# A change to a kernel

A Trainium2 kernel in raw Bass. Each change is traced through the code before it is run; then its result is given, and at the end why.

## The inputs

From the reference program:

~~~python
kernel_name = 'mk_conv_preact_d1_conv_nchw192_ee3bb5'
~~~

The reference program's inputs, by name, type and shape:

~~~text
x: float32 [8, 192, 128, 128]
L0_conv_Wi: float32 [64, 192]
L0_conv_bi: float32 [64]
L0_conv_W_ih: float32 [192, 64]
L0_conv_W_hh: float32 [192, 64]
L0_conv_b_ih: float32 [192]
L0_conv_b_hh: float32 [192]
L0_conv_Wo: float32 [192, 64]
L0_conv_bo: float32 [192]
~~~

## The kernel

This version passes the check below. Parts that the changes do not touch are left out, as marked.

~~~python
import concourse.bass as bass
from concourse import mybir
from contextlib import ExitStack
def gru_scan_2d_kernel(nc: bass.Bass, x, wi_t, bi, w_ih_t, w_hh_t, b_ih, b_hh, wo_t, bo,
                       avg_part, sel_low, sel_high_a, sel_high_b, out):
    fp32 = mybir.dt.float32
    ALU = mybir.AluOpType
    ACT = mybir.ActivationFunctionType
    B, C, HH, WW = x.shape
    D = wi_t.shape[1]
    P = 128
    EPS = 1e-5
    PX = HH * WW
    PAIRS = B // 2
    T = WW
    N2 = 2 * HH
    HALF = WW // 2
    TILE = 512
    ROWS = TILE // WW
    TILES = PX // TILE
    XW = 3 * TILE
    BW = 16
    NB = WW // BW
    CLOW = P
    CHIGH = C - CLOW
    SPART = C * PX // P
    CHUNK = 768
    CPI = SPART // CHUNK
    CHUNKS = 2 * CPI
    BNF = CHUNK // 2
    NSTAT = 2 * CPI
    PRO = SPART // XW
    N_WEIGHT_LOADS = 6 + 2 * (5 + 3 * 4)
    WSLOTS = 9
    PSLOTS = 4
    SXS = 6
    XPS = 3
    XFS = 3
    TSLOTS = 10
    assert 2 * CHUNKS == T and CHIGH == D == 64 and HH == WW == P
    x_px = x.rearrange("b c h w -> b c (h w)")
    out_px = out.rearrange("b c h w -> b c (h w)")
    x_flat = x.rearrange("b c h w -> b (c h w)").rearrange("b (p m) -> b p m", p=P)
    seq_next = nc.dram_tensor("seq_next", [P, NB, HH, BW], fp32).ap()
    hsum_last = [nc.dram_tensor(f"hsum_last{i}", [P, NB, HH, BW], fp32).ap() for i in range(2)]
    SIDE_BY_SIDE = T // 2
    S_GROUPS, S_MEANS, S_CHANNELS, S_DEVIATION, S_WEIGHTS, S_BIAS = (64, 65), 66, 67, 68, 69, 70
    PROJECT_FROM = 71
    project_at = {PROJECT_FROM + 7 * m // 4: m for m in range(TILES)}
    project_tile = [j if k == 0 else TILES - 1 - j for j in reversed(range(TILES // 2)) for k in range(2)]
    UNITS = 3 * TILES
    finish_tile_of = [j if k == 0 else TILES - 1 - j for j in range(TILES // 2) for k in range(2)]
    unit_at = {}
    for t in range(3, T):
        u = len(unit_at)
        if t < SIDE_BY_SIDE:
            free = t % 8 > 0
        else:
            free = t > S_BIAS and (t not in project_at or u % 3 != 1)
        if u < UNITS and free:
            unit_at[t] = u
    assert len(unit_at) == UNITS and max(project_at) + 2 < T
    unit_step = {u: t for t, u in unit_at.items()}
    N_ACT = sum(1 for t in unit_at if t < SIDE_BY_SIDE)
    N_DVE = UNITS - N_ACT
# ... lines 66 to 70 left out
    SQUARES = (64, 32, 16, 0)
# ... lines 72 to 74 left out
    def square_pieces(k):
        p = SQUARES[k]
        q = SQUARES[k - 1] if k else HH
        pieces = [(slice(p // BW, q // BW), slice(p, HH))]
        if k:
            pieces.append((slice(q // BW, NB), slice(p, q)))
        return pieces
    PIECES = sum(len(square_pieces(k)) for k in range(4))
    clear_at = {}
    for k, at in ((0, 101), (1, 117), (2, 124)):
        for blocks, rows in square_pieces(k):
            step = 2 if blocks.stop - blocks.start > 1 and (rows.stop - rows.start) <= 32 else 1
            for b in range(blocks.start, blocks.stop, step):
                clear_at[at] = (k, slice(b, min(b + step, blocks.stop)), rows)
                at += 1
    clear_after = [(slice(0, 1), slice(0, HH)), (slice(1, NB), slice(0, 16))]
    CLEARS = len(clear_at) + len(clear_after)
    ctx = ExitStack()
    with ctx:
        def sb(name, shape, dt=fp32):
            return ctx.enter_context(nc.sbuf_tensor(name, shape, dt))
        def sem(name):
            return ctx.enter_context(nc.semaphore(name))
        seq = sb("seq", [P, NB, HH, BW])
        hsum = sb("hsum", [P, NB, HH, BW])
        work = sb("work", [P, WSLOTS * XW])
        y = sb("y", [P, 2, TILE])
        bn = sb("bn", [P, 2, NSTAT * 6])
        h = sb("h", [P, 2, 2, N2])
        r = sb("r", [P, 2, N2])
        z = sb("z", [P, 2, N2])
        v = sb("v", [P, 2, N2])
        wi_low = sb("wi_low", [P, D])
        wi_high = sb("wi_high", [P, P])
        wa = sb("wa", [P, D])
        wb = sb("wb", [P, D])
        wc = sb("wc", [P, P])
        wh = sb("wh", [P, 3, D])
        wx = sb("wx", [P, 3, D])
        wo_a = sb("wo_a", [P, P])
        wo_b = sb("wo_b", [P, P])
        wo_c = sb("wo_c", [P, P])
        s_avg = sb("s_avg", [P, P])
        s_low = sb("s_low", [P, P])
# ... lines 119 to 131 left out
        xp = work[:, 0:XPS * XW].rearrange("p (s k n) -> p s k n", s=XPS, k=3)
        xf = work[:, XPS * XW:(XPS + XFS) * XW].rearrange("p (s k n) -> p s k n", s=XFS, k=3)
        at = (XPS + XFS) * XW
        hs = work[:, at:at + 4 * TILE].rearrange("p (s b r w) -> p s b r w", s=2, b=NB, r=2 * ROWS)
# ... lines 136 to 139 left out
        bank = [ctx.enter_context(nc.psum_tensor(f"bank{i}", [P, TILE], fp32)) for i in range(8)]
# ... lines 141 to 145 left out
        next_ps = bank[6]
        unit_ps = bank[7]
        stat_ps = bank[6]
        w_loaded = sem("w_loaded")
# ... lines 150 to 158 left out
        xp_loaded = [sem(f"xp_loaded{i}") for i in range(XPS)]
        xp_used = sem("xp_used")
        high_ready = sem("high_ready")
        staged = sem("staged")
        stage_stored = [sem(f"stage_stored{i}") for i in range(2)]
        seq_fetched = sem("seq_fetched")
        hsum_dumped = [sem(f"hsum_dumped{i}") for i in range(4)]
        hsum_cleared = sem("hsum_cleared")
        hs_loaded = [sem(f"hs_loaded{i}") for i in range(2)]
        xf_loaded = [sem(f"xf_loaded{i}") for i in range(XFS)]
        xf_stored = [sem(f"xf_stored{i}") for i in range(XFS)]
        unit_ready = sem("unit_ready")
        unit_biased = sem("unit_biased")
        unit_added = sem("unit_added")
        unit_finished = sem("unit_finished")
        xe_loaded = [sem(f"xe_loaded{i}") for i in range(TSLOTS)]
        xe_stored = [sem(f"xe_stored{i}") for i in range(TSLOTS)]
        fin_ready = sem("fin_ready")
        x_finished = sem("x_finished")
        stat_dve = sem("stat_dve")
        stat_pe = sem("stat_pe")
        stat_sd = sem("stat_sd")
        x_rn_ready = [sem(f"x_rn_ready{c}") for c in range(2)]
        x_z_ready = [sem(f"x_z_ready{c}") for c in range(2)]
        pre_r = [sem(f"pre_r{c}") for c in range(2)]
# ... lines 184 to 194 left out
        NSD = 17
        NSP = 3
        def state_before(g, t):
            return (T + 1) * g + t + 1
        def units_by_act(g, u):
            return N_ACT * (g - 1) + min(u, N_ACT)
        def units_by_dve(g, u):
            return N_DVE * (g - 1) + max(u - N_ACT, 0)
        def pair_of(view, c, t):
            j = t if t < HALF else T - 1 - t
            there_first = t < HALF
            if c == 0:
                block, k = 2 * j // BW, 2 * j % BW
                if there_first:
                    return view[:, block, :, k:k + 2]
                return view[:, block, :, k + 1:k - 1 if k else None:-1]
            if there_first:
                rows = view[:, :, 2 * j:2 * j + 2, :]
            else:
                rows = view[:, :, 2 * j + 1:2 * j - 1 if j else None:-1, :]
            return rows.rearrange("p b r w -> p r b w")
        def as_pair(buf, c):
            return buf.rearrange("p (s d) -> p s d", d=2) if c == 0 else buf.rearrange("p (d b w) -> p d b w", d=2, b=NB)
        def rows_of(i):
            first = ROWS * i
            if first < HALF:
                return slice(2 * first, 2 * (first + ROWS) - 1, 2)
            top = 2 * (T - 1 - first) + 1
            low = top - 2 * ROWS
            return slice(top, low if low >= 0 else None, -2)
        def rows_among_eight(i):
            return slice(0, 2 * ROWS - 1, 2) if ROWS * i < HALF else slice(2 * ROWS - 1, None, -2)
        def eight_rows(q):
            return slice(2 * ROWS * q, 2 * ROWS * (q + 1))
        def columns(rows, side):
            v = rows.rearrange("p b r (w s) -> p r b w s", s=2)
            return v[:, :, :, :, 0] if side == 0 else v[:, :, ::-1, ::-1, 1]
        def natural(ps, side):
            return ps.rearrange("p (r s b w) -> p r s b w", r=ROWS, s=2, b=NB)[:, :, side]
        def blocked(ps, side):
            return ps.rearrange("p (b r w s) -> p r b w s", b=NB, r=ROWS, s=2)[:, :, :, :, side]
        def half(tile, side):
            rows = tile.rearrange("p (r w) -> p r w", r=ROWS)
            rows = rows[:, :, 0:HALF] if side == 0 else rows[:, :, WW - 1:HALF - 1:-1]
            return rows.rearrange("p r (b w) -> p r b w", b=NB)
        LOW = slice(0, D)
        HIGH = slice(D, P)
        OUT_PARTS = ((0, 0, LOW, slice(0, D)), (0, 1, HIGH, slice(D, CLOW)), (1, 1, LOW, slice(0, D)),
# ... lines 243 to 245 left out
        def _(sp):
            def load_x(tile, pair, i, loaded):
                px = slice(i * TILE, (i + 1) * TILE)
                images = slice(2 * pair, 2 * pair + 2)
                sp.dma_start(tile[:, 0:2, :], x_px[images, 0:CLOW, px].rearrange("b c n -> c b n")).then_inc(loaded, 16)
                for k in range(2):
                    sp.dma_start(tile[k * D:(k + 1) * D, 2, :], x_px[2 * pair + k, CLOW:C, px]).then_inc(loaded, 16)
            def load_chunk(pair, n):
                k = CHUNKS * (pair - 1) + n
                if n >= SXS:
                    sp.wait_ge(sx_used, k - SXS + 1)
                elif pair == 1:
                    sp.wait_ge(x0_used, 3 * WSLOTS + XPS)
                else:
                    sp.wait_ge(xp_used, TILES * (pair - 1))
                src = x_flat[2 * pair + n % 2, :, n // 2 * CHUNK:(n // 2 + 1) * CHUNK]
                sp.dma_start(sx[:, k % SXS, :], src).then_inc(sx_loaded[k % SXS], 16)
            def load_next_x(pair, m):
                k = TILES * (pair - 1) + m
                if m < XPS:
                    sp.wait_ge(sx_used, CHUNKS * pair)
                else:
                    sp.wait_ge(xp_used, k - XPS + 1)
                load_x(xp[:, k % XPS], pair, project_tile[m], xp_loaded[k % XPS])
            def store_seq(pair, q):
                k = TILES // 2 * (pair - 1) + q
                sp.wait_ge(staged, 2 * (k + 1))
                rows = eight_rows(TILES // 2 - 1 - q)
                sp.dma_start(seq_next[:, :, rows, :], stage[:, k % 2]).then_inc(stage_stored[k % 2], 16)
            def fetch_seq(g, k):
                for c in range(2):
                    sp.wait_ge(x_z_ready[c], T * g + grown_at[k] + 1)
                stored = TILES // 2 * g + TILES // 2 - SQUARES[k] // (2 * ROWS)
                for a in range(2):
                    sp.wait_ge(stage_stored[a], 16 * ((stored + 1 - a) // 2))
                for blocks, rows in square_pieces(k):
                    sp.dma_start(seq[:, blocks, rows, :], seq_next[:, blocks, rows, :]).then_inc(seq_fetched, 16)
            def dump_hsum(g, k):
                for c in range(2):
                    sp.wait_ge(h_added[c], T * g + grown_at[k] + 1)
                for blocks, rows in square_pieces(k):
                    sp.dma_start(hsum_last[g % 2][:, blocks, rows, :], hsum[:, blocks, rows, :])\
                      .then_inc(hsum_dumped[k], 16)
            def load_hsum(g, q):
                k = TILES // 2 * (g - 1) + q
                if q == 0:
                    for a in range(4):
                        sp.wait_ge(hsum_dumped[a], 16 * len(square_pieces(a)) * g)
                if k >= 2:
                    sp.wait_ge(unit_ready, 6 * (k - 1))
                sp.dma_start(hs[:, k % 2], hsum_last[(g - 1) % 2][:, :, eight_rows(q), :]).then_inc(hs_loaded[k % 2], 16)
            def load_x_again(g, n):
                k = TILES * (g - 1) + n
                if k >= XFS:
                    sp.wait_ge(xf_stored[k % XFS], 96 * (k // XFS))
                i = finish_tile_of[n]
                px = slice(i * TILE, (i + 1) * TILE)
                for unit, a, lanes, channels in OUT_PARTS:
                    sp.dma_start(xf[lanes, k % XFS, unit, :], x_px[2 * (g - 1) + a, channels, px])\
                      .then_inc(xf_loaded[k % XFS], 16)
            def store_out(g, n):
                k = TILES * (g - 1) + n
                s = k % XFS
                sp.wait_ge(unit_added, units_by_act(g, 3 * (n + 1)))
                if units_by_dve(g, 3 * (n + 1)):
                    sp.wait_ge(unit_finished, units_by_dve(g, 3 * (n + 1)))
                i = finish_tile_of[n]
                px = slice(i * TILE, (i + 1) * TILE)
                for unit, a, lanes, channels in OUT_PARTS:
                    sp.dma_start(out_px[2 * (g - 1) + a, channels, px], xf[lanes, s, unit, :])\
                      .then_inc(xf_stored[s], 16)
            for j in range(PRO // 2):
# ... lines 318 to 330 left out
            for g in range(PAIRS):
                last, more = g > 0, g + 1 < PAIRS
                if more:
                    for n in range(4):
                        load_chunk(g + 1, n)
                if last:
                    dump_hsum(g - 1, 3)
                for t in range(-2, T):
                    if last and t in hsum_back_at:
                        load_hsum(g, hsum_back_at[t])
                    if last and t in out_at:
                        store_out(g, out_at[t])
                    if last and t in x_back_at:
                        load_x_again(g, x_back_at[t])
                    if more and 0 <= t < CHUNKS - 4:
                        load_chunk(g + 1, t + 4)
                    if more and t in x_next_at:
                        load_next_x(g + 1, x_next_at[t])
                    if more and t in seq_out_at:
                        store_seq(g + 1, seq_out_at[t])
                    if more and t in dump_at:
                        dump_hsum(g, dump_at[t])
                    if more and t in fetch_at:
                        fetch_seq(g, fetch_at[t])
                if more:
                    fetch_seq(g, 3)
            for i in range(TILES):
                s = i % TSLOTS
                if i < TSLOTS:
                    for c in range(2):
                        sp.wait_ge(x_z_ready[c], T * PAIRS)
                else:
                    sp.wait_ge(xe_stored[s], 48 * (i // TSLOTS))
                load_x(xe[:, s], PAIRS - 1, i, xe_loaded[s])
            for s in range(XFS):
                stored = TILES * (PAIRS - 1)
                sp.wait_ge(xf_stored[s], 96 * ((stored + XFS - 1 - s) // XFS))
        @block.gpsimd
        def _(pool):
            for weight in (wi_high, wo_a, wo_b):
                pool.memset(weight[:], 0.0)
            pool.memset(wo_c[:], 0.0).then_inc(w_zeroed, 1)
            for b in range(NB):
                pool.memset(hsum[:, b], 0.0).then_inc(hsum_cleared, 1)
            def clear(blocks, rows):
                pool.memset(hsum[:, blocks, rows, :], 0.0).then_inc(hsum_cleared, 1)
            def make_v(g, t, c):
                pool.wait_ge(z_ready[c], T * g + t + 1)
                pool.tensor_tensor(v[:, c, :], z[:, c, :], h[:, c, (t + 1) % 2, :], ALU.mult).then_inc(v_ready[c], 1)
            def add_h(g, t, c):
                pool.wait_ge(h_ready[c], state_before(g, t + 1))
                if T * g + t + c > 0:
                    pool.wait_ge(h_added[1 - c], T * g + t + c)
                px = pair_of(hsum, c, t)
                pool.tensor_tensor(px, px, as_pair(h[:, c, t % 2, :], c), ALU.add).then_inc(h_added[c], 1)
            def add_x(g, u):
                k = TILES * (g - 1) + u // 3
                biased = units_by_act(g, u) + 1
                pool.wait_ge(unit_biased, biased)
                pool.wait_ge(xf_loaded[k % XFS], 96 * (k // XFS + 1))
                to = xf[:, k % XFS, u % 3, :]
                pool.tensor_tensor(to, to, y[:, (biased - 1) % 2, :], ALU.add).then_inc(unit_added, 1)
            for g in range(PAIRS):
                if g > 0:
                    pool.wait_ge(hsum_dumped[3], 16 * len(square_pieces(3)) * g)
                    for blocks, rows in clear_after:
                        clear(blocks, rows)
                pool.wait_ge(hsum_cleared, NB + CLEARS * g)
                for t in range(T):
                    make_v(g, t, 0)
                    make_v(g, t, 1)
                    add_h(g, t, 0)
                    add_h(g, t, 1)
                    if g > 0 and t in unit_at and unit_at[t] < N_ACT:
                        add_x(g, unit_at[t])
                    if g + 1 < PAIRS and t in clear_at:
                        k, blocks, rows = clear_at[t]
                        pool.wait_ge(hsum_dumped[k], 16 * len(square_pieces(k)) * (g + 1))
                        clear(blocks, rows)
        @block.scalar
        def _(act):
            act.wait_ge(w_zeroed, 1)
            def load(dst, src):
                act.dma_start(dst, src).then_inc(w_loaded, 16)
            bo_col = bo.rearrange("(c o) -> c o", o=1)
            bi_col = bi.rearrange("(c o) -> c o", o=1)
            b_ih_col = b_ih.rearrange("(c o) -> c o", o=1)
# ... lines 418 to 424 left out
            for k in range(2):
                half = slice(k * D, (k + 1) * D)
                other = slice((1 - k) * D, (2 - k) * D)
                load(wi_high[half, other], wi_t[CLOW:C, :])
                load(wo_c[half, half], wo_t[:, CLOW:C])
                load((wo_a, wo_b)[k][half, :], wo_t[:, 0:CLOW])
                load(bi2[half, :], bi_col)
                load(bo_high[half, :], bo_col[CLOW:C, :])
                for gate in range(3):
                    of = slice(gate * D, (gate + 1) * D)
                    load(wx[half, gate, :], w_ih_t[:, of])
                    load(wh[half, gate, :], w_hh_t[:, of])
                    load(bih[half, gate:gate + 1], b_ih_col[of, :])
                    load(bhh[half, gate:gate + 1], b_hh_col[of, :])
            def deviation(g):
                act.wait_ge(stat_dve, NSD * g + 6)
                act.activation(sm[:, 1, :], sm[:, 0, :], ACT.Sqrt).then_inc(stat_sd, 1)
                act.preload_act_table(ACT.Sigmoid)
            def project_first():
                act.wait_ge(stat_dve, NSD)
                for i in range(TILES):
                    act.wait_ge(x0_used, i + 1)
                    ps = proj_ps[i % 2][:, :].rearrange("p (b r w) -> p b r w", b=NB, r=ROWS)
                    act.activation(seq[:, :, rows_of(i), :], ps, ACT.Identity, bias=bseq[:, 0:1])\
                       .then_inc(seq_written, 1)
            def project_next(pair, m):
                k = TILES * (pair - 1) + m
                s = k // 2 % 2
                act.wait_ge(xp_used, k + 1)
                if m % 2 == 0 and k >= 4:
                    act.wait_ge(stage_stored[s], 16 * (k // 4))
                ps = next_ps[:, :].rearrange("p (b r w) -> p b r w", b=NB, r=ROWS)
                act.activation(stage[:, s, :, rows_among_eight(project_tile[m]), :], ps, ACT.Identity,
                               bias=bseq[:, 0:1]).then_inc(staged, 1)
            def add_bias(g, u):
                k = units_by_act(g, u)
                act.wait_ge(unit_ready, UNITS * (g - 1) + u + 1)
                if k >= 2:
                    act.wait_ge(unit_added, k - 1)
                bias = bo_high if u % 3 == 2 else bo_low
                act.activation(y[:, k % 2, :], unit_ps[:, :], ACT.Identity, bias=bias[:, 0:1])\
                   .then_inc(unit_biased, 1)
            def gate_r(g, t, c):
                act.wait_ge(pre_r[c], T * g + t + 1)
                act.activation(r[:, c, :], rx_ps[c][:, 0:N2], ACT.Sigmoid, bias=brz[:, 0:1]).then_inc(r_ready[c], 1)
            def gate_z(g, t, c):
                act.wait_ge(pre_z[c], T * g + t + 1)
                act.activation(z[:, c, :], z_ps[c][:, 0:N2], ACT.Sigmoid, bias=brz[:, 1:2]).then_inc(z_ready[c], 1)
            def gate_n(g, t, c):
                act.wait_ge(t2_ready[c], T * g + t + 1)
                act.activation(hn_ps[c][:, 0:N2], r[:, c, :], ACT.Tanh, bias=bih[:, 2:3]).then_inc(n_ready[c], 1)
            def scan(g):
                for t in range(T):
                    gate_r(g, t, 0)
                    gate_z(g, t, 0)
                    gate_r(g, t, 1)
                    gate_n(g, t, 0)
                    gate_z(g, t, 1)
                    gate_n(g, t, 1)
                    if g > 0 and t in unit_at and unit_at[t] < N_ACT:
                        add_bias(g, unit_at[t])
                    if g + 1 < PAIRS and t == S_DEVIATION:
                        deviation(g + 1)
                    if g + 1 < PAIRS and t in project_at:
                        project_next(g + 1, project_at[t])
            def store_last(i):
                s = i % TSLOTS
                act.wait_ge(x_finished, i + 1)
                px = slice(i * TILE, (i + 1) * TILE)
                images = slice(2 * (PAIRS - 1), 2 * PAIRS)
                act.dma_start(out_px[images, 0:CLOW, px].rearrange("b c n -> c b n"), xe[:, s, 0:2, :])\
                   .then_inc(xe_stored[s], 16)
                for k in range(2):
                    act.dma_start(out_px[2 * (PAIRS - 1) + k, CLOW:C, px], xe[k * D:(k + 1) * D, s, 2, :])\
                       .then_inc(xe_stored[s], 16)
# ... lines 500 to 505 left out
            for s in range(TSLOTS):
                act.wait_ge(xe_stored[s], 48 * ((TILES + TSLOTS - 1 - s) // TSLOTS))
        @block.tensor
        def _(pe):
            pe.wait_ge(w_loaded, 16 * N_WEIGHT_LOADS)
            def group_means(g):
                pe.wait_ge(stat_dve, NSD * g + 2)
                pe.matmul(stat_ps[:, 0:2], s_avg[:, :], mv[:, :, 0], start=True, stop=True).then_inc(stat_pe, 1)
            def channel_stats(g):
                pe.wait_ge(stat_dve, NSD * g + 5)
                pe.matmul(stat_ps[:, 8:10], s_low[:, :], mv[:, 0, :], start=True, stop=True)
                pe.matmul(stat_ps[:, 10:12], s_low[:, :], mv[:, 1, :], start=True, stop=True)
                pe.matmul(stat_ps[:, 12:14], s_ha[:, :], mv[:, 0, :], start=True, stop=False)
                pe.matmul(stat_ps[:, 12:14], s_hb[:, :], mv[:, 1, :], start=False, stop=True).then_inc(stat_pe, 1)
            def mean_bias(g):
                pe.wait_ge(stat_dve, NSD * g + 13)
                pe.matmul(stat_ps[:, 16:17], wi_high[:, :], sm[:, 8, 2:3], start=True, stop=False,
                          skip_group_check=True)
                pe.matmul(stat_ps[HIGH, 16:17], wi_low[:, :], sm[:, 8, 0:1], start=False, stop=True,
                          skip_group_check=True)
                pe.matmul(stat_ps[LOW, 16:17], wi_low[:, :], sm[:, 8, 1:2], start=False, stop=True,
                          skip_group_check=True).then_inc(stat_pe, 1)
            def project_first():
                pe.wait_ge(stat_dve, NSD)
                for i in range(TILES):
# ... lines 531 to 538 left out
                    for side in range(2):
                        pe.matmul(blocked(ps, side)[HIGH], wa[:, :], half(x0[:, s, 0, :], side), start=False, stop=True,
                                  skip_group_check=True)
                        last = pe.matmul(blocked(ps, side)[LOW], wb[:, :], half(x0[:, s, 1, :], side), start=False,
                                         stop=True, skip_group_check=True)
                    last.then_inc(x0_used, 1)
            def project_high(pair, m, side):
                k = TILES * (pair - 1) + m
                tile = xp[:, k % XPS, 2, :]
                if side == 0:
                    pe.wait_ge(stat_dve, NSD * (pair + 1))
                    pe.wait_ge(xp_loaded[k % XPS], 48 * (k // XPS + 1))
                    if k > 0:
                        pe.wait_ge(staged, k)
                pe.matmul(blocked(next_ps[HIGH], side), wc[LOW, HIGH], half(tile[LOW], side), start=side == 0,
                          stop=False, skip_group_check=True)
                last = pe.matmul(blocked(next_ps[LOW], side), wc[HIGH, LOW], half(tile[HIGH], side), start=side == 0,
                                 stop=False, skip_group_check=True)
                if side == 1:
                    last.then_inc(high_ready, 1)
            def project_low(pair, m):
                k = TILES * (pair - 1) + m
                pe.wait_ge(high_ready, k + 1)
                for side in range(2):
                    pe.matmul(blocked(next_ps[HIGH], side), wa[:, :], half(xp[:, k % XPS, 0, :], side), start=False,
                              stop=True, skip_group_check=True)
                    last = pe.matmul(blocked(next_ps[LOW], side), wb[:, :], half(xp[:, k % XPS, 1, :], side),
                                     start=False, stop=True, skip_group_check=True)
                last.then_inc(xp_used, 1)
            def unit_begins(g, u):
                k = TILES // 2 * (g - 1) + u // 6
                pe.wait_ge(hs_loaded[k % 2], 16 * (k // 2 + 1))
                if units_by_act(g, u):
                    pe.wait_ge(unit_biased, units_by_act(g, u))
                if units_by_dve(g, u):
                    pe.wait_ge(unit_finished, units_by_dve(g, u))
            def sums(g, u, side):
                k = TILES // 2 * (g - 1) + u // 6
                return columns(hs[:, k % 2, :, rows_among_eight(finish_tile_of[u // 3]), :], side)
            def unit_half(g, u, side):
                if side == 0:
                    unit_begins(g, u)
                px = sums(g, u, side)
                if u % 3 == 1:
                    pe.matmul(natural(unit_ps[HIGH], side), wo_a[LOW, HIGH], px[LOW], start=side == 0, stop=True,
                              skip_group_check=True)
                    last = pe.matmul(natural(unit_ps[LOW], side), wo_b[HIGH, LOW], px[HIGH], start=side == 0,
                                     stop=True, skip_group_check=True)
                else:
                    wo = (wo_a, wo_b) if u % 3 == 0 else (wo_c, wo_c)
                    pe.matmul(natural(unit_ps[LOW], side), wo[0][LOW, LOW], px[LOW], start=side == 0, stop=True,
                              skip_group_check=True)
                    last = pe.matmul(natural(unit_ps[HIGH], side), wo[1][HIGH, HIGH], px[HIGH], start=side == 0,
                                     stop=True, skip_group_check=True)
                if side == 1:
                    last.then_inc(unit_ready, 1)
            def x_part(ps, gate, c, t, start):
                px = pair_of(seq, c, t)
                pe.matmul(as_pair(ps[LOW, :], c), wx[HIGH, gate, :], px[HIGH], start=start, stop=False,
                          skip_group_check=True)
                return pe.matmul(as_pair(ps[HIGH, :], c), wx[LOW, gate, :], px[LOW], start=start, stop=False,
                                 skip_group_check=True)
            def x_z(g, t, c):
                if T * g + t > 0:
                    pe.wait_ge(z_ready[c], T * g + t)
                x_part(z_ps[c][:, 0:N2], 1, c, t, True).then_inc(x_z_ready[c], 1)
            def x_r(g, t, c):
                if T * g + t > 0:
                    pe.wait_ge(t2_ready[c], T * g + t)
                x_part(rx_ps[c][:, 0:N2], 0, c, t, True)
            def x_n(g, t, c):
                x_part(rx_ps[c][:, N2:2 * N2], 2, c, t, False).then_inc(x_rn_ready[c], 1)
            def h_part(ps, gate, t, c, start):
                state = h[:, c, (t + 1) % 2, :]
                pe.matmul(ps[LOW, 0:N2], wh[LOW, gate, :], state[LOW], start=start, stop=True, skip_group_check=True)
                return pe.matmul(ps[HIGH, 0:N2], wh[HIGH, gate, :], state[HIGH], start=start, stop=True,
                                 skip_group_check=True)
            def h_r(g, t, c):
                pe.wait_ge(x_rn_ready[c], T * g + t + 1)
                pe.wait_ge(h_ready[c], state_before(g, t))
                h_part(rx_ps[c], 0, t, c, False).then_inc(pre_r[c], 1)
            def h_n(g, t, c):
                h_part(hn_ps[c], 2, t, c, True).then_inc(pre_n[c], 1)
            def h_z(g, t, c):
                pe.wait_ge(x_z_ready[c], T * g + t + 1)
                h_part(z_ps[c], 1, t, c, False).then_inc(pre_z[c], 1)
            def scan(g):
                if g == 0:
                    pe.wait_ge(seq_written, TILES)
                else:
                    pe.wait_ge(seq_fetched, 16 * PIECES * g)
                x_r(g, 0, 0)
                x_n(g, 0, 0)
                x_z(g, 0, 0)
                for t in range(T):
                    u = unit_at[t] if g > 0 and t in unit_at else None
                    m = project_at[t] if g + 1 < PAIRS and t in project_at else None
                    crossed = u is not None and u % 3 == 1
                    straight = u is not None and u % 3 != 1
                    h_r(g, t, 0)
                    x_r(g, t, 1)
                    h_n(g, t, 0)
                    x_n(g, t, 1)
                    h_z(g, t, 0)
                    x_z(g, t, 1)
                    h_r(g, t, 1)
                    if m is not None:
                        project_high(g + 1, m, 0)
                    if crossed:
                        unit_half(g, u, 0)
                    h_n(g, t, 1)
                    if m is not None:
                        project_high(g + 1, m, 1)
                    if crossed:
                        unit_half(g, u, 1)
                    if t + 1 < T:
                        x_r(g, t + 1, 0)
                    h_z(g, t, 1)
                    if t + 1 < T:
                        x_n(g, t + 1, 0)
                    if straight:
                        unit_half(g, u, 0)
                    if t + 1 < T:
                        x_z(g, t + 1, 0)
                    if straight:
                        unit_half(g, u, 1)
                    if m is not None:
                        project_low(g + 1, m)
                    if g + 1 < PAIRS:
                        if t == S_MEANS:
                            group_means(g + 1)
                        if t == S_CHANNELS:
                            channel_stats(g + 1)
                        if t == S_BIAS:
                            mean_bias(g + 1)
            def finish_last():
                for c in range(2):
                    pe.wait_ge(h_added[c], T * PAIRS)
                for i in range(TILES):
                    s = i % 2
                    if i >= 2:
                        pe.wait_ge(x_finished, i - 1)
                    for k, wo in enumerate((wo_a, wo_b, wo_c)):
                        for side in range(2):
                            last = pe.matmul(natural(fin_ps[s][k][:, :], side), wo[:, :],
                                             columns(hsum[:, :, rows_of(i), :], side), start=side == 0, stop=True,
                                             skip_group_check=True)
                    last.then_inc(fin_ready, 1)
            group_means(0)
            channel_stats(0)
# ... lines 689 to 695 left out
        def _(dve):
            def weights_prepared():
                dve.wait_ge(w_loaded, 16 * N_WEIGHT_LOADS)
                dve.tensor_tensor(brz[:, 0:2], bih[:, 0:2], bhh[:, 0:2], ALU.add).then_inc(w_ready, 1)
                dve.tensor_scalar(wo_a[:, :], wo_a[:, :], 0.25, None, ALU.mult).then_inc(w_ready, 1)
                dve.tensor_scalar(wo_b[:, :], wo_b[:, :], 0.25, None, ALU.mult).then_inc(w_ready, 1)
                dve.tensor_scalar(wo_c[:, :], wo_c[:, :], 0.25, None, ALU.mult).then_inc(w_ready, 1)
            def half_chunk_stats(pair, n, k):
                c = CHUNKS * (pair - 1) + n
                if k == 0:
                    dve.wait_ge(sx_loaded[c % SXS], 16 * (c // SXS + 1))
                to = 12 * (n // 2) + 6 * k
                ins = dve.bn_stats(bn[:, n % 2, to:to + 6], sx[:, c % SXS, k * BNF:(k + 1) * BNF])
                if k == 1:
                    ins.then_inc(sx_used, 1)
            def make_t1(g, t, c):
                k = T * g + t
                dve.wait_ge(r_ready[c], k + 1)
                dve.wait_ge(pre_n[c], k + 1)
                dve.scalar_tensor_tensor(out=r[:, c, :], in0=hn_ps[c][:, 0:N2], scalar=bhh[:, 2:3], in1=r[:, c, :],
                                         op0=ALU.add, op1=ALU.mult).then_inc(t1_ready[c], 1)
            def make_t2(g, t, c):
                dve.wait_ge(t1_ready[c], T * g + t + 1)
                dve.tensor_tensor(r[:, c, :], rx_ps[c][:, N2:2 * N2], r[:, c, :], ALU.add).then_inc(t2_ready[c], 1)
            def make_u(g, t, c):
                dve.wait_ge(n_ready[c], T * g + t + 1)
                dve.wait_ge(z_ready[c], T * g + t + 1)
                dve.scalar_tensor_tensor(out=hn_ps[c][:, N2:2 * N2], in0=z[:, c, :], scalar=1.0, in1=hn_ps[c][:, 0:N2],
                                         op0=ALU.subtract, op1=ALU.mult).then_inc(u_ready[c], 1)
            def make_h(g, t, c):
                k = T * g + t
                dve.wait_ge(u_ready[c], k + 1)
                dve.wait_ge(v_ready[c], k + 1)
                if k >= 2:
                    dve.wait_ge(h_added[c], k - 1)
                dve.tensor_tensor(h[:, c, t % 2, :], v[:, c, :], hn_ps[c][:, N2:2 * N2], ALU.subtract)\
                   .then_inc(h_ready[c], 1)
            def add_x(g, u):
                k = TILES * (g - 1) + u // 3
                of = u % 3
                dve.wait_ge(unit_ready, UNITS * (g - 1) + u + 1)
                dve.wait_ge(xf_loaded[k % XFS], 96 * (k // XFS + 1))
                to = xf[:, k % XFS, of, :]
                dve.scalar_tensor_tensor(out=to, in0=unit_ps[:, :], scalar=(bo_high if of == 2 else bo_low)[:, 0:1],
                                         in1=to, op0=ALU.add, op1=ALU.add).then_inc(unit_finished, 1)
            def scan(g):
                for c in range(2):
                    if g > 0:
                        dve.wait_ge(h_added[c], T * g)
                    dve.memset(h[:, c, 1, :], 0.0).then_inc(h_ready[c], 1)
                for t in range(T):
                    stats = g + 1 < PAIRS and t < CHUNKS
                    make_t1(g, t, 0)
                    make_t2(g, t, 0)
                    make_t1(g, t, 1)
                    make_u(g, t, 0)
                    make_t2(g, t, 1)
                    make_h(g, t, 0)
                    if stats:
                        half_chunk_stats(g + 1, t, 0)
                    make_u(g, t, 1)
                    make_h(g, t, 1)
                    if stats:
                        half_chunk_stats(g + 1, t, 1)
                    if g > 0 and t in unit_at and unit_at[t] >= N_ACT:
                        add_x(g, unit_at[t])
                    if g + 1 < PAIRS:
                        if t in S_GROUPS:
                            stats_of_groups(g + 1, S_GROUPS.index(t))
                        if t == S_MEANS:
                            mean_squares(g + 1)
                        if t == S_CHANNELS:
                            channel_variance(g + 1)
                        if t == S_WEIGHTS:
                            scaled_weights(g + 1)
                        if t == S_BIAS:
                            seq_bias(g + 1)
            def stat_done(g, k):
                dve.wait_ge(stat_dve, NSD * g + k)
            def stats_of_groups(g, a):
                if g > 0:
                    dve.wait_ge(sx_used, CHUNKS * g)
                dve.bn_aggr(mv[:, a, :], bn[:, a, :]).then_inc(stat_dve, 1)
            def mean_squares(g):
                stat_done(g, 2)
                dve.wait_ge(stat_pe, NSP * g + 1)
                dve.tensor_tensor(sm[:, 2, 0:2], mv[:, :, 0], stat_ps[:, 0:2], ALU.subtract).then_inc(stat_dve, 1)
                stat_done(g, 3)
                dve.tensor_tensor(sm[:, 3, 0:2], sm[:, 2, 0:2], sm[:, 2, 0:2], ALU.mult).then_inc(stat_dve, 1)
                stat_done(g, 4)
                dve.tensor_tensor(mv[:, :, 1], mv[:, :, 1], sm[:, 3, 0:2], ALU.add).then_inc(stat_dve, 1)
            def channel_variance(g):
                dve.wait_ge(stat_pe, NSP * g + 2)
                chan = stat_ps[:, 8:14].rearrange("p (i k) -> p i k", k=2)
                dve.tensor_scalar(sm[:, 0, :], chan[:, :, 1], EPS, None, ALU.add).then_inc(stat_dve, 1)
                dve.tensor_copy(sm[:, 4, :], chan[:, :, 0]).then_inc(stat_dve, 1)
            def scaled_weights(g):
# ... lines 793 to 798 left out
                stat_done(g, 10)
                dve.tensor_scalar(sm[:, 10, :], sm[:, 7, :], -0.5, 1.5, ALU.mult, ALU.add).then_inc(stat_dve, 1)
                stat_done(g, 11)
                dve.tensor_tensor(sm[:, 11, :], sm[:, 5, :], sm[:, 10, :], ALU.mult).then_inc(stat_dve, 1)
                stat_done(g, 12)
                dve.scalar_tensor_tensor(out=sm[:, 8, :], in0=sm[:, 4, :], scalar=-1.0, in1=sm[:, 11, :],
                                         op0=ALU.mult, op1=ALU.mult).then_inc(stat_dve, 1)
                dve.tensor_scalar(wa[:, :], wi_low[:, :], sm[:, 11, 0:1], None, ALU.mult).then_inc(stat_dve, 1)
                dve.tensor_scalar(wb[:, :], wi_low[:, :], sm[:, 11, 1:2], None, ALU.mult).then_inc(stat_dve, 1)
                dve.tensor_scalar(wc[:, :], wi_high[:, :], sm[:, 11, 2:3], None, ALU.mult).then_inc(stat_dve, 1)
            def seq_bias(g):
                dve.wait_ge(stat_pe, NSP * g + 3)
                dve.tensor_tensor(bseq[:, :], stat_ps[:, 16:17], bi2[:, :], ALU.add).then_inc(stat_dve, 1)
            def finish_last():
                for i in range(TILES):
                    s = i % TSLOTS
                    dve.wait_ge(fin_ready, i + 1)
                    dve.wait_ge(xe_loaded[s], 48 * (i // TSLOTS + 1))
                    for k in range(3):
                        ins = dve.scalar_tensor_tensor(
                            out=xe[:, s, k, :], in0=fin_ps[i % 2][k][:, :],
                            scalar=(bo_low if k < 2 else bo_high)[:, 0:1], in1=xe[:, s, k, :],
                            op0=ALU.add, op1=ALU.add)
                    ins.then_inc(x_finished, 1)
# ... lines 823 to 843 left out
def kernel(x, L0_conv_Wi, L0_conv_bi, L0_conv_W_ih, L0_conv_W_hh, L0_conv_b_ih, L0_conv_b_hh, L0_conv_Wo, L0_conv_bo):
# ... lines 845 to 872 left out
    args = [nc.dram_tensor(name, a.shape, mybir.dt.from_np(a.dtype), kind="ExternalInput").ap()
            for name, a in arrays.items()]
    out = nc.dram_tensor("out", arrays["x"].shape, mybir.dt.float32, kind="ExternalOutput").ap()
# ... lines 876 to 878 left out
~~~

## The check

Each version is built for the chip and then run in the instruction-level simulator with its race detector on. The run must end, and the outputs must be finite and agree with the reference within bounds. A version can fail by a data race, a semaphore race, a deadlock, NaN or inf, wrong values, a read of memory that it has not written, or a refusal by the build. The simulator fills memory that was never written with NaN and refuses most reads of bytes that still belong to an earlier tile. The race detector takes semaphore waits and drains, with what follows from them, as order. Queue order serves between TensorE's matmuls and transposes, except in the row-tile case below; on another engine it does not order a compute instruction's write after an earlier compute instruction's read, whatever the distance. It also counts as data races, when nothing orders them, two engines on one PSUM bank and 32-partition quadrant, reads included; two matmuls from different row tiles of one tiling mode into one bank and quadrant; and two Pool instructions in which different Q7 cores both read or both write the same 16 partitions, the cores being counted from each operand's start partition. A wait on an engine's compute instruction covers its earlier compute instructions. Most reads of SBUF or PSUM bytes last written under another tensor's name are refused, padding included.

## Change 1, to the kernel above

~~~diff
--- before.py
+++ after.py
@@ -42,6 +42,7 @@
     out_px = out.rearrange("b c h w -> b c (h w)")
     x_flat = x.rearrange("b c h w -> b (c h w)").rearrange("b (p m) -> b p m", p=P)
     seq_next = nc.dram_tensor("seq_next", [P, NB, HH, BW], fp32).ap()
+    ident_dram = nc.dram_tensor("ident_dram", [D, D], fp32).ap()
     hsum_last = [nc.dram_tensor(f"hsum_last{i}", [P, NB, HH, BW], fp32).ap() for i in range(2)]
     SIDE_BY_SIDE = T // 2
     S_GROUPS, S_MEANS, S_CHANNELS, S_DEVIATION, S_WEIGHTS, S_BIAS = (64, 65), 66, 67, 68, 69, 70
@@ -98,7 +99,7 @@
         seq = sb("seq", [P, NB, HH, BW])
         hsum = sb("hsum", [P, NB, HH, BW])
         work = sb("work", [P, WSLOTS * XW])
-        y = sb("y", [P, 2, TILE])
+        ident = sb("ident", [P, D])
         bn = sb("bn", [P, 2, NSTAT * 6])
         h = sb("h", [P, 2, 2, N2])
         r = sb("r", [P, 2, N2])
@@ -168,7 +169,10 @@
         xf_loaded = [sem(f"xf_loaded{i}") for i in range(XFS)]
         xf_stored = [sem(f"xf_stored{i}") for i in range(XFS)]
         unit_ready = sem("unit_ready")
-        unit_biased = sem("unit_biased")
+        unit_begun = sem("unit_begun")
+        ident_zeroed = sem("ident_zeroed")
+        ident_written = sem("ident_written")
+        ident_loaded = sem("ident_loaded")
         unit_added = sem("unit_added")
         unit_finished = sem("unit_finished")
         xe_loaded = [sem(f"xe_loaded{i}") for i in range(TSLOTS)]
@@ -301,6 +305,8 @@
                 i = finish_tile_of[n]
                 px = slice(i * TILE, (i + 1) * TILE)
                 for unit, a, lanes, channels in OUT_PARTS:
+                    if 3 * n + unit < N_ACT and unit != 1:
+                        lanes = HIGH if lanes == LOW else LOW
                     sp.dma_start(xf[lanes, k % XFS, unit, :], x_px[2 * (g - 1) + a, channels, px])\
                       .then_inc(xf_loaded[k % XFS], 16)
             def store_out(g, n):
@@ -370,6 +376,8 @@
             for weight in (wi_high, wo_a, wo_b):
                 pool.memset(weight[:], 0.0)
             pool.memset(wo_c[:], 0.0).then_inc(w_zeroed, 1)
+            pool.memset(ident[0:D, :], 0.0)
+            pool.memset(ident[D:P, :], 1.0).then_inc(ident_zeroed, 1)
             for b in range(NB):
                 pool.memset(hsum[:, b], 0.0).then_inc(hsum_cleared, 1)
             def clear(blocks, rows):
@@ -383,13 +391,6 @@
                     pool.wait_ge(h_added[1 - c], T * g + t + c)
                 px = pair_of(hsum, c, t)
                 pool.tensor_tensor(px, px, as_pair(h[:, c, t % 2, :], c), ALU.add).then_inc(h_added[c], 1)
-            def add_x(g, u):
-                k = TILES * (g - 1) + u // 3
-                biased = units_by_act(g, u) + 1
-                pool.wait_ge(unit_biased, biased)
-                pool.wait_ge(xf_loaded[k % XFS], 96 * (k // XFS + 1))
-                to = xf[:, k % XFS, u % 3, :]
-                pool.tensor_tensor(to, to, y[:, (biased - 1) % 2, :], ALU.add).then_inc(unit_added, 1)
             for g in range(PAIRS):
                 if g > 0:
                     pool.wait_ge(hsum_dumped[3], 16 * len(square_pieces(3)) * g)
@@ -401,8 +402,6 @@
                     make_v(g, t, 1)
                     add_h(g, t, 0)
                     add_h(g, t, 1)
-                    if g > 0 and t in unit_at and unit_at[t] < N_ACT:
-                        add_x(g, unit_at[t])
                     if g + 1 < PAIRS and t in clear_at:
                         k, blocks, rows = clear_at[t]
                         pool.wait_ge(hsum_dumped[k], 16 * len(square_pieces(k)) * (g + 1))
@@ -436,6 +435,14 @@
                     load(wh[half, gate, :], w_hh_t[:, of])
                     load(bih[half, gate:gate + 1], b_ih_col[of, :])
                     load(bhh[half, gate:gate + 1], b_hh_col[of, :])
+            act.wait_ge(ident_zeroed, 1)
+            act.dma_start(ident_dram, ident[LOW, :]).then_inc(ident_written, 16)
+            act.wait_ge(ident_written, 16)
+            diagonal = ident_dram.rearrange("a b -> (a b)")[0:D * D:D + 1].rearrange("(a o) -> a o", o=1)
+            act.dma_start(diagonal, ident[HIGH, 0:1]).then_inc(ident_written, 16)
+            act.wait_ge(ident_written, 32)
+            for lanes in (LOW, HIGH):
+                act.dma_start(ident[lanes, :], ident_dram).then_inc(ident_loaded, 16)
             def deviation(g):
                 act.wait_ge(stat_dve, NSD * g + 6)
                 act.activation(sm[:, 1, :], sm[:, 0, :], ACT.Sqrt).then_inc(stat_sd, 1)
@@ -457,13 +464,11 @@
                 act.activation(stage[:, s, :, rows_among_eight(project_tile[m]), :], ps, ACT.Identity,
                                bias=bseq[:, 0:1]).then_inc(staged, 1)
             def add_bias(g, u):
-                k = units_by_act(g, u)
+                k = TILES * (g - 1) + u // 3
                 act.wait_ge(unit_ready, UNITS * (g - 1) + u + 1)
-                if k >= 2:
-                    act.wait_ge(unit_added, k - 1)
                 bias = bo_high if u % 3 == 2 else bo_low
-                act.activation(y[:, k % 2, :], unit_ps[:, :], ACT.Identity, bias=bias[:, 0:1])\
-                   .then_inc(unit_biased, 1)
+                act.activation(xf[:, k % XFS, u % 3, :], unit_ps[:, :], ACT.Identity, bias=bias[:, 0:1])\
+                   .then_inc(unit_added, 1)
             def gate_r(g, t, c):
                 act.wait_ge(pre_r[c], T * g + t + 1)
                 act.activation(r[:, c, :], rx_ps[c][:, 0:N2], ACT.Sigmoid, bias=brz[:, 0:1]).then_inc(r_ready[c], 1)
@@ -569,29 +574,54 @@
                 k = TILES // 2 * (g - 1) + u // 6
                 pe.wait_ge(hs_loaded[k % 2], 16 * (k // 2 + 1))
                 if units_by_act(g, u):
-                    pe.wait_ge(unit_biased, units_by_act(g, u))
+                    pe.wait_ge(unit_added, units_by_act(g, u))
                 if units_by_dve(g, u):
                     pe.wait_ge(unit_finished, units_by_dve(g, u))
             def sums(g, u, side):
                 k = TILES // 2 * (g - 1) + u // 6
                 return columns(hs[:, k % 2, :, rows_among_eight(finish_tile_of[u // 3]), :], side)
-            def unit_half(g, u, side):
+            def crossed_half(g, u, side):
                 if side == 0:
                     unit_begins(g, u)
-                px = sums(g, u, side)
                 if u % 3 == 1:
-                    pe.matmul(natural(unit_ps[HIGH], side), wo_a[LOW, HIGH], px[LOW], start=side == 0, stop=True,
+                    px = sums(g, u, side)
+                    pe.matmul(natural(unit_ps[HIGH], side), wo_a[LOW, HIGH], px[LOW], start=side == 0,
+                              stop=u >= N_ACT, skip_group_check=True)
+                    last = pe.matmul(natural(unit_ps[LOW], side), wo_b[HIGH, LOW], px[HIGH], start=side == 0,
+                                     stop=u >= N_ACT, skip_group_check=True)
+                else:
+                    px = unit_x(g, u, side)
+                    pe.matmul(natural(unit_ps[HIGH], side), ident[LOW, :], px[LOW], start=side == 0, stop=False,
                               skip_group_check=True)
-                    last = pe.matmul(natural(unit_ps[LOW], side), wo_b[HIGH, LOW], px[HIGH], start=side == 0,
-                                     stop=True, skip_group_check=True)
+                    last = pe.matmul(natural(unit_ps[LOW], side), ident[HIGH, :], px[HIGH], start=side == 0,
+                                     stop=False, skip_group_check=True)
+                if side == 1:
+                    last.then_inc(unit_ready if u >= N_ACT else unit_begun, 1)
+            def straight_half(g, u, side):
+                first = u >= N_ACT
+                if side == 0:
+                    if first:
+                        unit_begins(g, u)
+                    else:
+                        pe.wait_ge(unit_begun, units_by_act(g, u) + 1)
+                if u % 3 == 1:
+                    px = unit_x(g, u, side)
+                    weights = (ident, ident)
+                    columns_of = (slice(0, D), slice(0, D))
                 else:
-                    wo = (wo_a, wo_b) if u % 3 == 0 else (wo_c, wo_c)
-                    pe.matmul(natural(unit_ps[LOW], side), wo[0][LOW, LOW], px[LOW], start=side == 0, stop=True,
-                              skip_group_check=True)
-                    last = pe.matmul(natural(unit_ps[HIGH], side), wo[1][HIGH, HIGH], px[HIGH], start=side == 0,
-                                     stop=True, skip_group_check=True)
+                    px = sums(g, u, side)
+                    weights = (wo_a, wo_b) if u % 3 == 0 else (wo_c, wo_c)
+                    columns_of = (LOW, HIGH)
+                pe.matmul(natural(unit_ps[LOW], side), weights[0][LOW, columns_of[0]], px[LOW],
+                          start=first and side == 0, stop=True, skip_group_check=True)
+                last = pe.matmul(natural(unit_ps[HIGH], side), weights[1][HIGH, columns_of[1]], px[HIGH],
+                                 start=first and side == 0, stop=True, skip_group_check=True)
                 if side == 1:
                     last.then_inc(unit_ready, 1)
+            def unit_x(g, u, side):
+                k = TILES * (g - 1) + u // 3
+                pe.wait_ge(xf_loaded[k % XFS], 96 * (k // XFS + 1))
+                return natural(xf[:, k % XFS, u % 3, :], side)
             def x_part(ps, gate, c, t, start):
                 px = pair_of(seq, c, t)
                 pe.matmul(as_pair(ps[LOW, :], c), wx[HIGH, gate, :], px[HIGH], start=start, stop=False,
@@ -625,6 +655,7 @@
             def scan(g):
                 if g == 0:
                     pe.wait_ge(seq_written, TILES)
+                    pe.wait_ge(ident_loaded, 32)
                 else:
                     pe.wait_ge(seq_fetched, 16 * PIECES * g)
                 x_r(g, 0, 0)
@@ -633,8 +664,8 @@
                 for t in range(T):
                     u = unit_at[t] if g > 0 and t in unit_at else None
                     m = project_at[t] if g + 1 < PAIRS and t in project_at else None
-                    crossed = u is not None and u % 3 == 1
-                    straight = u is not None and u % 3 != 1
+                    crossed = u is not None and (u < N_ACT or u % 3 == 1)
+                    straight = u is not None and (u < N_ACT or u % 3 != 1)
                     h_r(g, t, 0)
                     x_r(g, t, 1)
                     h_n(g, t, 0)
@@ -645,23 +676,23 @@
                     if m is not None:
                         project_high(g + 1, m, 0)
                     if crossed:
-                        unit_half(g, u, 0)
+                        crossed_half(g, u, 0)
                     h_n(g, t, 1)
                     if m is not None:
                         project_high(g + 1, m, 1)
                     if crossed:
-                        unit_half(g, u, 1)
+                        crossed_half(g, u, 1)
                     if t + 1 < T:
                         x_r(g, t + 1, 0)
                     h_z(g, t, 1)
                     if t + 1 < T:
                         x_n(g, t + 1, 0)
                     if straight:
-                        unit_half(g, u, 0)
+                        straight_half(g, u, 0)
                     if t + 1 < T:
                         x_z(g, t + 1, 0)
                     if straight:
-                        unit_half(g, u, 1)
+                        straight_half(g, u, 1)
                     if m is not None:
                         project_low(g + 1, m)
                     if g + 1 < PAIRS:
~~~

### Trace

1. The diff, hunk by hunk.
- DRAM: new `ident_dram` [64, 64].
- SBUF: `y` (4 KiB per partition) goes, `ident` [128, 64] (256 B) comes.
- Semaphores: `unit_biased` goes; `unit_begun`, `ident_zeroed`, `ident_written`, `ident_loaded` come.
- `load_x_again`: swaps the lanes of units 0 and 2 when `3 * n + unit < N_ACT`.
- Pool: two half-height memsets of `ident`; `add_x` and its call removed.
- Scalar queue: builds the identity through DRAM.
- `add_bias`: writes `xf` directly and increments `unit_added`.
- PE: `unit_half` becomes `crossed_half` and `straight_half`, plus `unit_x`; bank 7; `scan` waits on `ident_loaded`, and units below N_ACT run both halves.

2. Constants. TILES = 16384/512 = 32 and UNITS = 96. For t in 3..63 with t % 8 > 0 there are 5 + 7·7 = 54 steps, so N_ACT = 54 and N_DVE = 42. Since 54 = 3·18, tiles 0 to 17 are wholly ACT's and no tile is mixed.

3. Identity values. Both memsets precede `ident_zeroed`. The first DMA sends zeros from `ident[LOW, :]`, and `wait_ge(ident_written, 16)` closes it. The diagonal slice 0:4096:65 has 64 elements, the last at 63·65 = 4095, in bounds; its source `ident[HIGH, 0:1]` is 64 ones. The wait for 32 precedes both loads back, so the overwrite of `ident` follows both reads. PE waits `ident_loaded` 32 from two DMAs. The values are right. Whether the builder dislikes the strided [64, 1] destination is not shown; an element-wise descriptor is slow but legal.

4. Pool neighbours of the new memsets. The queue is now:
`pool.memset(wo_c[:], 0.0).then_inc(w_zeroed, 1)`
`pool.memset(ident[0:D, :], 0.0)`
`pool.memset(ident[D:P, :], 1.0).then_inc(ident_zeroed, 1)`
`pool.memset(hsum[:, b], 0.0)`
Does any pair use different Q7 cores on one group of 16 partitions? The check counts cores from each operand's start partition. For `wo_c`, starting at 0, partitions 64-79 belong to core 4. For `ident[0:D]`, cores 0 to 3 write 0-63, which agrees with `wo_c`. For `ident[D:P]`, the start is 64, so core 0 writes 64-79, core 1 writes 80-95, and so on to core 3 on 112-127. So core 4 (`wo_c`) and core 0 (`ident`) both write 64-79. The next instruction, `hsum[:, 0]`, writes 64-79 with core 4 again.

5. Does a wait stand between them? None of these lines has a `pool.wait_ge`; the first Pool wait comes in the g loop. The Trainium skill's GPSIMD page says that consecutive Pool instructions are not a barrier between cores, so queue order gives nothing. That page also gives core k the partitions 16k..16k+15 for ordinary work, under which no cores would differ; the check's own counting is from the start partition and decides here. Does the rule need common bytes? It names pairs that both read as well, and two reads of common bytes would never be a value hazard, so the rule concerns the partitions rather than the bytes. The pair fits it. Every Pool operand printed before the change starts at partition 0 (`v[:, c, :]`, `hsum[:, blocks, rows, :]`, `xf[:, ...]`), so this is the first mismatch. The suspicion stands.

6. PE row tiles in bank 7. For u = 0, `crossed_half` writes HIGH from row tile 0 and LOW from row tile 64. `straight_half` then writes LOW from row tile 0 and HIGH from row tile 64: different row tiles, same quadrants. Are they ordered? `pe.wait_ge(unit_begun, units_by_act(g, u) + 1)` waits for 1 at g = 1, u = 0, and 54 at u = 53; the increment sits on the last crossed matmul of side 1 and covers its earlier ones. They are ordered.

7. Accumulation. The crossed side 0 has start=True on each quadrant pair and clears the bank's bits there. Side 1, start=False, finds its columns clear and overwrites. The straight matmuls have `first` False and add to set bits. The next unit's start waits `unit_added` for the ACT read. This is sound.

8. Lanes. For unit 0, the loaded x for output LOW lies in HIGH lanes, and `ident[HIGH, :]` sends it to LOW. Unit 1 keeps its lanes and adds through straight `ident`. Tiles 18 and up stay unswapped, as DVE's `add_x` expects. `natural` on both `xf` and `unit_ps` uses the same pixel order, shape [64, 4, 8, 8]. Stores use unswapped lanes, matching PSUM. The printed part of `OUT_PARTS` agrees; its tail is left out.

9. `xf` hazards. PE waits `xf_loaded` 96·(k // 3 + 1) before reading. ACT overwrites after `unit_ready`, whose increment is on the last straight matmul and covers every PE read. `store_out` waits `unit_added` = 54(g−1) + min(3(n+1), 54), the same count as before. A slot reload waits for `xf_stored`. No gap appears.

10. Counts. For u < 54 only `straight_half` raises `unit_ready`, while crossed raises `unit_begun`. For u ≥ 54 exactly one of the two halves runs and raises `unit_ready`. The total stays 96 per pass, so `load_hsum`'s `6 * (k - 1)` holds.

11. Deadlock. PE now waits on `xf_loaded` inside the step where Pool once waited at its end. `x_back_at` is left out; the SP loop starting at −2 while unit 0 runs at step 3 is consistent with loads issued some steps ahead, though the exact lead cannot be read. No printed SP wait closes a cycle. Dropping Pool's `add_x` leaves no waiter on `unit_biased` in the printed lines.

12. Weighing. Data flow, PSUM order and counts all close. The one fault found is the Pool memset starting at partition 64 between full-height memsets, on every schedule and at the very start of the program. The forecast is a data race on partitions 64-127, between `ident[D:P, :]` and the memset of `wo_c` before it or of `hsum` after it. The remaining doubt is whether the detector applies the rule to writes without common bytes.

Verdict before the run: it fails with a data race (chance of passing: 27 in 100).

### Result

The version was refused by the build.

~~~text
ValueError: Your last dimension for ident_dram ap.ap=[[65, 64]] isn't contiguous! This results in O(n) DMAs for 1 element each. Fix or silence with `dma_start(..., allow_slow_non_contiguous=True)` or `with nc.allow_non_contiguous_dma(reason=...)`, which add [1, 1] padding
  line 907, in kernel: gru_scan_2d_kernel(nc, *args, out)
  line 409, in gru_scan_2d_kernel: @block.scalar
  line 442, in _: act.dma_start(diagonal, ident[HIGH, 0:1]).then_inc(ident_written, 16)
~~~

## Trying a fix

The build refuses the second DMA on ident_dram. `[0:D * D:D + 1]` turns 4096 flat elements into 64 elements 65 apart, and the trailing axis of size one leaves `ap=[[65, 64]]`, so the last dimension is not contiguous. The line that defines `diagonal`, added by the change, sets this off; step 3 named the stride but took it as legal. A repair can produce the same diagonal with contiguous runs. Sixty-four rows of 65 elements, each a one and 64 zeros, put the ones at 0, 65, ..., 4095; their first 4096 elements read as 64 by 64 are the identity. Building those rows in SBUF also removes the memset at partition 64 that step 4 suspected, with Q7 cores counted from another start than in its neighbours.

~~~diff
--- before.py
+++ after.py
@@ -43,5 +43,5 @@
     x_flat = x.rearrange("b c h w -> b (c h w)").rearrange("b (p m) -> b p m", p=P)
     seq_next = nc.dram_tensor("seq_next", [P, NB, HH, BW], fp32).ap()
-    ident_dram = nc.dram_tensor("ident_dram", [D, D], fp32).ap()
+    ident_dram = nc.dram_tensor("ident_dram", [D, D + 1], fp32).ap()
     hsum_last = [nc.dram_tensor(f"hsum_last{i}", [P, NB, HH, BW], fp32).ap() for i in range(2)]
     SIDE_BY_SIDE = T // 2
@@ -101,4 +101,5 @@
         work = sb("work", [P, WSLOTS * XW])
         ident = sb("ident", [P, D])
+        ident_rows = sb("ident_rows", [D, D + 1])
         bn = sb("bn", [P, 2, NSTAT * 6])
         h = sb("h", [P, 2, 2, N2])
@@ -377,6 +378,6 @@
                 pool.memset(weight[:], 0.0)
             pool.memset(wo_c[:], 0.0).then_inc(w_zeroed, 1)
-            pool.memset(ident[0:D, :], 0.0)
-            pool.memset(ident[D:P, :], 1.0).then_inc(ident_zeroed, 1)
+            pool.memset(ident_rows[:, 0:1], 1.0)
+            pool.memset(ident_rows[:, 1:D + 1], 0.0).then_inc(ident_zeroed, 1)
             for b in range(NB):
                 pool.memset(hsum[:, b], 0.0).then_inc(hsum_cleared, 1)
@@ -437,11 +438,9 @@
                     load(bhh[half, gate:gate + 1], b_hh_col[of, :])
             act.wait_ge(ident_zeroed, 1)
-            act.dma_start(ident_dram, ident[LOW, :]).then_inc(ident_written, 16)
+            act.dma_start(ident_dram, ident_rows[:, :]).then_inc(ident_written, 16)
             act.wait_ge(ident_written, 16)
-            diagonal = ident_dram.rearrange("a b -> (a b)")[0:D * D:D + 1].rearrange("(a o) -> a o", o=1)
-            act.dma_start(diagonal, ident[HIGH, 0:1]).then_inc(ident_written, 16)
-            act.wait_ge(ident_written, 32)
+            square = ident_dram.rearrange("a b -> (a b)")[0:D * D].rearrange("(a b) -> a b", b=D)
             for lanes in (LOW, HIGH):
-                act.dma_start(ident[lanes, :], ident_dram).then_inc(ident_loaded, 16)
+                act.dma_start(ident[lanes, :], square).then_inc(ident_loaded, 16)
             def deviation(g):
                 act.wait_ge(stat_dve, NSD * g + 6)
~~~

Every DMA on `ident_dram` now has a contiguous last dimension, and the wait for 16 orders the one write before both reads. The two memsets touch disjoint columns and start at partition 0, so their cores agree with the neighbours'. `ident_rows` takes 260 bytes per partition, well inside the 4 KiB that `y` gave up. What remains is a fault that the build stop hid: the left-out `x_back_at` lead for PE's earlier wait, or the order of row tiles in bank 7, though steps 6 and 9 hold. Chance of passing: 80 in 100.

The patched version passed the check.

The run confirms that with contiguous transfers the build accepts the kernel and the outputs agree with the reference; the patched version was not run on a chip. It cures the fault and adds no order. One DMA and one wait go, the identity still passes through DRAM, and the price is a second small SBUF tensor. The half-height memsets of change 1 never ran, so no run shows the race suspected in step 4.

## Why change 1 failed

The deciding rule is the builder's, as its message states it: in a raw Bass kernel like this one, a DMA whose last dimension is not contiguous is refused unless the slow form is explicitly permitted. A trailing dimension of size 1 made by `rearrange` does not count as that contiguous dimension. The printed column loads that stood before the change, such as `bi_col`, use the same `rearrange`, but step through their source one element at a time, so the rule never touched them. The Trainium skill's DMA page treats a strided last dimension as one descriptor per element, a matter of cost rather than of wrong data.

On a chip. The build refuses this version, so no program exists and nothing reaches a chip.

The trace in hindsight. Step 3 went wrong. It checked the range and count of the diagonal and then wrote "Whether the builder dislikes the strided [64, 1] destination is not shown; an element-wise descriptor is slow but legal." Legality was assumed, and the question was left out of step 12 altogether. A refusal by the build comes before any race can be detected, so it ranked first.

Steps 4 and 5 named a second suspect: `pool.memset(ident[D:P, :], 1.0)` counts its cores from partition 64, so core 0 writes 64-79, where core 4 writes for the neighbouring full-height memsets. Under the check's rule that pair is a race, but no run reached it. The patched version does not have it, since its memsets all start at partition 0.

To carry over. When a change adds a DMA over a strided slice such as a matrix diagonal, work out the step of its last dimension and look for the explicit non-contiguous permission, on the call or in a `with` block around it; a trailing size-1 dimension made by `rearrange` did not count as contiguous here.
